# A change to a kernel

A Trainium2 kernel in raw Bass for eight cores. Each change is traced through the code before it is run; then its result is given, and at the end why.

## The inputs

From the reference program:

~~~python
kernel_name = 'mk_xattn_ffn_d2_seqx_r8_8f30dc'
~~~

The reference program's inputs, by name, type and shape, before any split over the cores:

~~~text
x: float32 [8, 128, 512]
ctx_4096: float32 [8, 128, 512]
mask_Bx1x4096_ff1: float32 [8, 1, 512]
mask_1x1xSxS2_ff0: float32 [1, 1, 128, 128]
L0_xattn_Wq: float32 [64, 128]
L0_xattn_bq: float32 [64]
L0_xattn_Wk: float32 [64, 128]
L0_xattn_bk: float32 [64]
L0_xattn_Wv: float32 [64, 128]
L0_xattn_bv: float32 [64]
L0_xattn_Wo: float32 [128, 64]
L0_xattn_bo: float32 [128]
L0_ffn_w_gate: float32 [1376, 512]
L0_ffn_w_up: float32 [1376, 512]
L0_ffn_w_down: float32 [512, 1376]
L1_xattn_Wq: float32 [4096, 512]
L1_xattn_Wk: float32 [1024, 512]
L1_xattn_Wv: float32 [1024, 512]
L1_xattn_Wo: float32 [512, 4096]
L1_xattn_q_norm_w: float32 [128]
L1_xattn_k_norm_w: float32 [128]
L1_ffn_w12: float32 [1024, 512]
L1_ffn_b12: float32 [1024]
L1_ffn_w3: float32 [512, 512]
L1_ffn_b3: float32 [512]
~~~

## The kernel

This version passes the check below. Parts that the changes do not touch are left out, as marked.

~~~python
from contextlib import ExitStack
import concourse.bass as bass
from concourse import mybir
F32 = mybir.dt.float32
FR = mybir.dt.float32r
ACT = mybir.ActivationFunctionType
ALU = mybir.AluOpType
AX_X = mybir.AxisListType.X
CORES = 8
P = 128
D = 512
KC = D // P
EPS = 1e-5
H0, DH0 = 8, 8
E0 = H0 * DH0
STACK = 32
NPATCH = D // P
MASKED = -1e30
KVH, GROUP, HD = 8, 4, 128
INTER = 1376
NBLK = -(-INTER // D)
LASTW = INTER - (NBLK - 1) * D
STREAM = (["k0", "k1", "v0", "g0", "u0", "g1", "u1", "d0", "g2", "u2", "d1", "d2", "v1", "q0", "q1"]
          + [n for g in range(2, KVH) for n in ([f"q{g}"] + [f"o{g - 3}"] * (g > 2))]
          + [f"o{g}" for g in range(KVH - 3, KVH)] + ["G", "U", "D"])
AT = {name: i for i, name in enumerate(STREAM)}
WHOLE = ("k0", "k1", "v0", "v1")
WIDTH = {"g2": LASTW, "u2": LASTW}
PARTS = {"d2": -(-LASTW // P)}
STAGES, SPLITS = 10, 4
UNSPLIT = WHOLE + ("g0", "u0", "q0", "G", "U", "D")
SPLIT = [n for n in STREAM if n not in UNSPLIT]
SPLIT_AT = {name: i for i, name in enumerate(SPLIT)}
SPLIT_PARTS = {name: 2 if name[0] == "o" else PARTS.get(name, KC) for name in SPLIT}
UNITS = [(name, a, min(a + 2, SPLIT_PARTS[name])) for name in SPLIT for a in range(0, SPLIT_PARTS[name], 2)]
def done_count(name, part=None):
    return max(i + 1 for i, (n, a, b) in enumerate(UNITS) if n == name and (part is None or a <= part < b))
def used(name):
    return AT[name] + 1
def turned_parts(n):
    return n + 1 + (n >= NBLK - 1)
DOWN = ["d0", "d1", "d2"]
GATE = ["g0", "g1", "g2"]
UP = ["u0", "u1", "u2"]
HALF = D // 2
BIAS_STEPS = (3, 4, 5)
STEPS = KVH + 3
AHEAD = (1, 1, 1, 2, 2, 2, 2, 1, 1, 0, 0)
def units_ahead(s):
    at = SPLIT_AT["q3"] + sum(AHEAD[:s])
    return sum(name in SPLIT[at:at + AHEAD[s]] for name, _, _ in UNITS)
def share(n, i, of):
    return n * (i + 1) // of - n * i // of
FILL = 16
def wait(eng, sem, value):
    if value > 0:
        eng.wait_ge(sem, value)
def build(nc, A, out):
    with ExitStack() as ctx:
        def alloc(stack):
            return lambda name, shape, dt=F32: stack.enter_context(nc.sbuf_tensor(name, shape, dt))
        ps = ctx.enter_context(nc.psum_tensor("ps", [P, 8, 512], F32))
        g_ = alloc(ctx)
        with nc.sbuf_tensor("stage", [P, STAGES, KC, D], F32) as stage:
# ... lines 65 to 68 left out
        xn = g_("xn", [P, D])
# ... lines 70 to 72 left out
        ctxT = g_("ctxT", [P, KC, P])
# ... lines 74 to 90 left out
        with ExitStack() as l0:
            a_ = alloc(l0)
            ctx_nat = a_("ctx_nat", [P, D])
            wst = a_("wst", [P, 4, P])
            stack_col = a_("stack_col", [P, 6])
            q_sel = a_("q_sel", [P, 1])
            q_bias = a_("q_bias", [P, 2])
            wv0 = a_("wv0", [P, E0])
            bv0 = a_("bv0", [P, E0])
            sel_f32 = a_("sel_f32", [2, STACK * 4])
            sel_rows = a_("sel_rows", [2, STACK * 4], FR)
            mask_row = a_("mask_row", [1, D])
            mask_step = a_("mask_step", [1, D])
            key_ones = a_("key_ones", [2, D])
            key_rows = a_("key_rows", [2, D], FR)
            q_stack = a_("q_stack", [P, 2, D])
            k_stack = a_("k_stack", [P, 2, D])
            v_aug = a_("v_aug", [P, NPATCH, H0, STACK])
            neg_pad = a_("neg_pad", [P, 2, 4, P])
            pT0 = a_("pT0", [P, 4, 2, 4, P])
            o_raw = a_("o_raw", [P, 2, 4, P])
            rden0 = a_("rden0", [P, 2, 4 * GROUP])
            o_tile = a_("o_tile", [P, NPATCH, E0])
            gel = a_("gel", [P, 2, P])
            gel_masked = a_("gel_masked", [P, 2, P])
            wo0 = a_("wo0", [P, 2, P])
            bo_row = a_("bo_row", [1, P])
            mask_g = a_("mask_g", [P, 2, P])
            zeros = a_("zeros", [P, D], mybir.dt.bfloat16)
        with ExitStack() as l1:
            a_ = alloc(l1)
# ... lines 122 to 144 left out
        names = """x_in wst_in early_in ctxT_in ctx_in value_in late_in att_in out_written
            ident_zero ident_ready const_ready zeros_ready
            chunk_used
            stats_ready mean_ready var_ready ln_rstd xn_ready ln_turned hT_ready hT_hi_ready hT_lo_ready hi_ready lo_ready q_eps_ready
            sel_zero sel_built sel_ready ones_built key_ready wst_ready q_sel_ready q_bias_ready mask_step_ready
            mask_ready factor_ready k_stack_done q_stack_done k_stack_ready q_stack_ready q_max_ready
            v0_done v0_ready vaug_zero vaug_ready neg_zero s0_done max0_ready max_turned st0_done exp0_ready pv0_done
            o_raw_ready o_raw_turned rden0_ready o0_ready oT0_done gelu_ready gel_ready wo0_done half0_ready x_ready
            k_copied v_copied ksq_ready ksum_ready kvar_ready krstd_ready knorm_ready kT_done kT_copied
            half_done silu_ready gated_ready g_turned gT_ready gT_hi_ready gT_lo_ready
            sq_ready qsum_ready qvar_ready rq_ready qnorm_ready q_turned qT_ready
            s_done masked_ready negmax_ready exp_ready rden_ready pn_ready p_turned pT_ready
            pv_done oT_ready oT_hi_ready oT_lo_ready
            bias_hi_ready bias_lo_ready""".split()
        S = {n: ctx.enter_context(nc.semaphore(n)) for n in names}
        w_in = [ctx.enter_context(nc.semaphore(f"w_in{i}")) for i in range(STAGES)]
        K0_BANK, Q0_BANK, V0_BANK = 4, 6, 3
        S_BANKS = 0, 2, 4, 2
        MAX_BANKS = 0, 2
        ST_BANKS = 0, 4, 2, 0
        PV0_BANKS, TURN0_BANKS = (4, 2), (5, 3)
        KV_BANKS = 6, 7, 6, 6
        LN_BANKS = 4, 5
        GT_BANK, DOWN_BANK = 6, 7
        KT_BANKS = 4, 5
        G1T_BANKS = 6, 4
        QT_BANK, S_BANK, PT_BANK, OT_BANK, WO_BANK = 2, 3, 4, 5, 6
        def pair_cols(q):
            return slice(2 * P * q, 2 * P * (q + 1))
        def tiles(bank):
            return ps[:, bank:bank + 2, :].rearrange("p a (s n) -> p a s n", n=P)
        def heads(bank, n=GROUP):
            return ps[:, bank].rearrange("p (h d) -> p h d", h=n)
        def slot_of(name):
            return AT[name] % STAGES
        def chunk_in(eng, name):
            eng.wait_ge(w_in[slot_of(name)], 16 * (AT[name] // STAGES + 1))
        block = ctx.enter_context(nc.Block())
        @block.sync
        def _(sp):
            sp.dma_start(x[:], A["x"]).then_inc(S["x_in"], 16)
            sp.dma_start(wst[:], A["wst"]).then_inc(S["wst_in"], 16)
            sp.dma_start(ctx_nat[:], A["ctx"]).then_inc(S["ctx_in"], 16)
            sp.dma_start(wv0[:], A["wv0"]).then_inc(S["ctx_in"], 16)
            sp.dma_start(bv0[:], A["bv0"].partition_broadcast(P)).then_inc(S["value_in"], 16)
            sp.dma_start(norm_w[:, 0:2], A["norm_w"]).then_inc(S["late_in"], 16)
            sp.dma_start(bo_row[:], A["bo0"].rearrange("d o -> o d")).then_inc(S["late_in"], 16)
            sp.dma_start(ctxT[:], A["ctxT"]).then_inc(S["ctxT_in"], 16)
            def chunk_load(c):
                name = STREAM[c]
                if c >= STAGES:
                    sp.wait_ge(S["chunk_used"], c - STAGES + 1)
                n, w = PARTS.get(name, KC), WIDTH.get(name, D)
                sp.dma_start(stage[:, slot_of(name), 0:n, :w], A["weights"][c, :, 0:n, :w])\
                  .then_inc(w_in[slot_of(name)], 16)
            for c in range(STAGES):
                chunk_load(c)
            for c in range(STAGES, len(STREAM)):
                if STREAM[c] == "q0":
                    sp.wait_ge(S["half0_ready"], 2)
                    sp.dma_start(mask1[:], A["mask1"]).then_inc(S["att_in"], 16)
                    sp.dma_start(bias_in[:], A["bias"]).then_inc(S["att_in"], 16)
                chunk_load(c)
            sp.wait_ge(S["x_ready"], 3)
            sp.dma_start(out, x[:]).then_inc(S["out_written"], 16)
            sp.wait_ge(S["out_written"], 16)
        @block.gpsimd
        def _(pool):
            V = nc.gpsimd
            V.memset(neghalf[:], -0.5).then_inc(S["const_ready"], 1)
            V.memset(zeros[:], 0.0).then_inc(S["zeros_ready"], 1)
            V.memset(key_ones[:], 1.0).then_inc(S["ones_built"], 1)
            V.memset(sel_f32[:], 0.0).then_inc(S["sel_zero"], 1)
            V.memset(ident[:], 0.0).then_inc(S["ident_zero"], 1)
            V.memset(ones[:], 1.0).then_inc(S["const_ready"], 1)
            V.memset(v_aug[:], 0.0).then_inc(S["vaug_zero"], 1)
            pool.wait_ge(S["sel_zero"], 1)
            V.affine_select(out=sel_f32[:].rearrange("p (h c) -> p h c", c=STACK),
                            in_=sel_f32[:].rearrange("p (h c) -> p h c", c=STACK),
                            compare_op=ALU.not_equal, fill=1.0, base=-3 * DH0,
                            pattern=[[0, 4], [1, STACK]], channel_multiplier=-1).then_inc(S["sel_built"], 1)
            pool.wait_ge(S["ident_zero"], 1)
            V.affine_select(out=ident[:], in_=ident[:], compare_op=ALU.not_equal, fill=1.0, base=0,
                            pattern=[[-1, P]], channel_multiplier=1).then_inc(S["ident_ready"], 1)
            def ln_power(i):
                pool.wait_ge(S["var_ready"], i + 1)
                V.tensor_tensor(rstd[:], vareps[:], neghalf[:, 0:1], ALU.pow).then_inc(S["ln_rstd"], 1)
            pool.wait_ge(S["const_ready"], 2)
            pool.wait_ge(S["wst_in"], 16)
            V.memset(wst[:].rearrange("p m (h c) -> p m h c", c=STACK)[:, 1::2, :, DH0:3 * DH0], 0.0)\
             .then_inc(S["wst_ready"], 1)
            ln_power(0)
            V.memset(neg_pad[:], 0.0).then_inc(S["neg_zero"], 1)
            pool.wait_ge(S["vaug_zero"], 1)
            V.memset(v_aug[:, :, :, DH0:DH0 + 1], 1.0).then_inc(S["vaug_ready"], 1)
            ln_power(1)
            pool.wait_ge(S["k_copied"], 2)
            V.tensor_tensor(k_norm[:], k_raw[:], k_raw[:], ALU.mult).then_inc(S["ksq_ready"], 1)
            pool.wait_ge(S["kvar_ready"], 1)
            V.tensor_tensor(krstd[:], kvar[:], neghalf[:], ALU.pow).then_inc(S["krstd_ready"], 1)
            pool.wait_ge(S["krstd_ready"], 1)
            V.tensor_tensor(k_norm[:], k_raw[:], krstd[:].unsqueeze(2).broadcast_to([P, KVH, HD]), ALU.mult)\
             .then_inc(S["knorm_ready"], 1)
            for s in range(STEPS):
                if s < KVH:
                    pool.wait_ge(S["qvar_ready"], s + 1)
                    V.tensor_tensor(rq[:], qvar[:], neghalf[:, 0:GROUP], ALU.pow).then_inc(S["rq_ready"], 1)
                if 1 <= s <= KVH:
                    g = s - 1
                    pool.wait_ge(S["rden_ready"], g + 1)
                    V.tensor_tensor(prob[:, g % 2], prob[:, g % 2],
                                    rden[:, g % 2].unsqueeze(2).broadcast_to([P, GROUP, P]), ALU.mult)\
                     .then_inc(S["pn_ready"], 1)
                if s in BIAS_STEPS:
                    i = BIAS_STEPS.index(s)
                    cols = slice(i * D, (i + 1) * D)
                    pool.wait_ge(S["bias_hi_ready"], i + 1)
                    V.tensor_tensor(bias_lo[:, cols], bias_in[:, cols], bias_hi[:, cols].bitcast(F32), ALU.subtract)\
                     .then_inc(S["bias_lo_ready"], 1)
            ln_power(3)
        @block.scalar
        def _(act):
            def copy(o, i):
                return nc.scalar.activation(o, i, ACT.Copy)
            high_units = iter(UNITS)
            def hi(n):
                for _ in range(n):
# ... lines 272 to 275 left out
                    s, w = SPLIT_AT[name] % SPLITS, WIDTH.get(name, D)
                    copy(w_hi[:, s, a:b, :w], stage[:, slot_of(name), a:b, :w]).then_inc(S["hi_ready"], 1)
            act.dma_start(mask_row[:], A["mask"]).then_inc(S["early_in"], 16)
            act.dma_start(stack_col[:], A["stack_col"]).then_inc(S["early_in"], 16)
            mask_pairs = A["mask"].rearrange("o (q a n) -> o a q n", q=2, a=2)
            act.dma_start(mask_g[0:E0], mask_pairs[0, 0].partition_broadcast(E0)).then_inc(S["late_in"], 16)
            act.dma_start(mask_g[E0:P], mask_pairs[0, 1].partition_broadcast(E0)).then_inc(S["late_in"], 16)
            act.dma_start(wo0[:], A["wo0"]).then_inc(S["late_in"], 16)
            act.wait_ge(S["sel_built"], 1)
            copy(sel_rows[:], sel_f32[:]).then_inc(S["sel_ready"], 1)
            act.wait_ge(S["ones_built"], 1)
            copy(key_rows[:], key_ones[:]).then_inc(S["key_ready"], 1)
            def q_evac(q):
                act.wait_ge(S["q_stack_done"], q + 1)
                for g in range(2):
                    nc.scalar.activation(q_stack[:, g, pair_cols(q)], ps[:, Q0_BANK + q, g * 2 * P:(g + 1) * 2 * P],
                                         ACT.Identity, bias=q_bias[:, g:g + 1]).then_inc(S["q_stack_ready"], 1)
            def kv_copy(i):
                act.wait_ge(S["chunk_used"], used(WHOLE[i]))
                dst = (k_raw, v)[i // 2][:, 4 * (i % 2):4 * (i % 2) + 4]
                copy(dst, heads(KV_BANKS[i])).then_inc(S[("k_copied", "v_copied")[i // 2]], 1)
            def exp0(u):
                act.wait_ge(S["st0_done"], u + 1)
                nc.scalar.activation(pT0[:, u], tiles(ST_BANKS[u]), ACT.Exp, scale=float(DH0) ** -0.5)\
                  .then_inc(S["exp0_ready"], 1)
            def gelu0(q):
                act.wait_ge(S["oT0_done"], q + 1)
                nc.scalar.activation(gel[:, q], ps[:, PV0_BANKS[q], 0:P], ACT.Gelu).then_inc(S["gelu_ready"], 1)
            act.wait_ge(S["q_bias_ready"], 1)
            q_evac(0)
            q_evac(1)
            for u in range(4):
                exp0(u)
            gelu0(0)
            gelu0(1)
            kv_copy(0)
            kv_copy(1)
            def ln_evac(i):
                for half in range(2):
                    act.wait_ge(S["ln_turned"], 2 * i - 1 + half)
                    copy(hT[:, 2 * half:2 * half + 2], heads(LN_BANKS[half])[:, 0:2]).then_inc(S["hT_ready"], 1)
                if i < 3:
                    act.wait_ge(S["hT_ready"], 2 * i)
                    copy(hT_hi[:], hT[:]).then_inc(S["hT_hi_ready"], 1)
# ... lines 320 to 396 left out
        def _(dve):
            V = nc.vector
# ... lines 399 to 406 left out
            def ln_low(i):
                dve.wait_ge(S["hT_hi_ready"], i)
                V.tensor_tensor(hT_lo[:], hT[:], hT_hi[:].bitcast(F32), ALU.subtract).then_inc(S["hT_lo_ready"], 1)
# ... lines 410 to 419 left out
            def stats_of(half=None):
                n = HALF
                src = x[:] if half is None else x[:, half * n:(half + 1) * n]
                V.bn_stats(stats[:, half or 0], src).then_inc(S["stats_ready"], 1)
            def mean_of(i, parts=1):
                dve.wait_ge(S["stats_ready"], i + 1 + (i >= 1))
                V.bn_aggr(meanvar[:], stats[:, 0:parts]).then_inc(S["mean_ready"], 1)
                dve.wait_ge(S["mean_ready"], i + 1)
            def variance(i):
                V.tensor_scalar(vareps[:], meanvar[:, 1:2], EPS, None, ALU.add).then_inc(S["var_ready"], 1)
            def normalize(i, parts=1):
                dve.wait_ge(S["ln_rstd"], 1 if i == 0 else 3)
                n = D // parts
                for h in range(parts):
                    V.tensor_scalar(xn[:, h * n:(h + 1) * n], x[:, h * n:(h + 1) * n], meanvar[:, 0:1], rstd[:],
                                    ALU.subtract, ALU.mult).then_inc(S["xn_ready"], 1)
            def center(i, parts=1):
                mean_of(i, parts)
                for half in range(2):
                    cols = slice(half * HALF, (half + 1) * HALF)
                    V.tensor_scalar(xn[:, cols], x[:, cols], meanvar[:, 0:1], None, ALU.subtract).then_inc(S["xn_ready"], 1)
                variance(i)
                if i == 2:
                    dve.wait_ge(S["var_ready"], i + 1)
                    V.tensor_scalar(q_eps[:], vareps[:], EPS, None, ALU.mult).then_inc(S["q_eps_ready"], 1)
            dve.wait_ge(S["early_in"], 32)
            V.tensor_scalar(mask_step[:], mask_row[:], 0.0, -MASKED, ALU.is_gt, ALU.mult).then_inc(S["mask_step_ready"], 1)
            V.scalar_tensor_tensor(q_sel[:], stack_col[:, 4:5], 1.0, stack_col[:, 5:6], ALU.add, ALU.add)\
             .then_inc(S["q_sel_ready"], 1)
            dve.wait_ge(S["mask_step_ready"], 1)
            dve.wait_ge(S["key_ready"], 1)
            V.tensor_scalar(key_rows[0:1, :], mask_step[:], MASKED, None, ALU.add).then_inc(S["mask_ready"], 1)
            dve.wait_ge(S["x_in"], 16)
            stats_of()
            mean_of(0)
            variance(0)
            dve.wait_ge(S["q_sel_ready"], 1)
            V.tensor_scalar(q_bias[:], stack_col[:, 1:4:2], q_sel[:], None, ALU.mult).then_inc(S["q_bias_ready"], 1)
            normalize(0, 2)
            def k_evac(q):
                dve.wait_ge(S["k_stack_done"], q + 1)
                V.tensor_tensor(k_stack[:, :, pair_cols(q)], ps[:, K0_BANK + q].rearrange("p (g n) -> p g n", g=2),
                                stack_col[:, 0:4:2].unsqueeze(2).broadcast_to([P, 2, 2 * P]), ALU.add)\
                 .then_inc(S["k_stack_ready"], 1)
            def max0(u):
                q, half = divmod(u, 2)
                dve.wait_ge(S["s0_done"], u + 1)
                V.tensor_reduce(neg_pad[:, q].rearrange("p s (h c) -> p h s c", c=STACK)
                                [:, 2 * half:2 * half + 2, :, 3 * DH0 + 1],
                                tiles(S_BANKS[u]), AX_X, ALU.max, negate=True).then_inc(S["max0_ready"], 1)
            def q_max(q):
                dve.wait_ge(S["max_turned"], q + 1)
                stack = q_stack[:, :, pair_cols(q)].rearrange("p g (s n) -> p s g n", n=P)
                V.tensor_tensor(stack, ps[:, MAX_BANKS[q]].rearrange("p (s g n) -> p s g n", s=2, g=2), stack, ALU.add)\
                 .then_inc(S["q_max_ready"], 1)
            def o_evac(q):
                dve.wait_ge(S["pv0_done"], q + 1)
                V.tensor_copy(o_raw[:, q], heads(PV0_BANKS[q])).then_inc(S["o_raw_ready"], 1)
            def out0(q):
                dve.wait_ge(S["o_raw_turned"], q + 1)
                o = ps[:, TURN0_BANKS[q]].rearrange("p (h c) -> p h c", c=STACK)
                V.reciprocal(rden0[:, q].unsqueeze(2), o[:, :, DH0:DH0 + 1]).then_inc(S["rden0_ready"], 1)
                dve.wait_ge(S["rden0_ready"], q + 1)
                V.tensor_tensor(o_tile[:, 2 * q:2 * q + 2].rearrange("p s (h e) -> p (s h) e", e=DH0), o[:, :, 0:DH0],
                                rden0[:, q].unsqueeze(2).broadcast_to([P, 4 * GROUP, DH0]), ALU.mult)\
                 .then_inc(S["o0_ready"], 1)
            def mask_gel(q):
                dve.wait_ge(S["gelu_ready"], q + 1)
                V.tensor_tensor(gel_masked[:, q], gel[:, q], mask_g[:, q], ALU.mult).then_inc(S["gel_ready"], 1)
            def add0(q):
                dve.wait_ge(S["wo0_done"], q + 1)
                V.tensor_tensor(x[:, pair_cols(q)], ps[:, TURN0_BANKS[q], 0:2 * P], x[:, pair_cols(q)], ALU.add)\
                 .then_inc(S["half0_ready"], 1)
                dve.wait_ge(S["half0_ready"], q + 1)
                stats_of(q)
            dve.wait_ge(S["vaug_ready"], 1)
            dve.wait_ge(S["value_in"], 16)
            dve.wait_ge(S["v0_done"], 1)
            V.tensor_tensor(v_aug[:, :, :, 0:DH0],
                            ps[:, V0_BANK, 0:NPATCH * E0].rearrange("p (s h e) -> p s h e", s=NPATCH, h=H0),
                            bv0[:].rearrange("p (h e) -> p h e", e=DH0).unsqueeze(1).broadcast_to([P, NPATCH, H0, DH0]),
                            ALU.add).then_inc(S["v0_ready"], 1)
            k_evac(0)
            k_evac(1)
            dve.wait_ge(S["neg_zero"], 1)
            max0(0)
            max0(1)
            dve.wait_ge(S["q_stack_ready"], 4)
            q_max(0)
            max0(2)
            max0(3)
            q_max(1)
            dve.wait_ge(S["late_in"], 16 * 5)
            V.tensor_scalar(norm_w[:, 2:3], norm_w[:, 0:1], norm_w[:, 1:2], float(HD) ** -0.5,
                            ALU.mult, ALU.mult).then_inc(S["factor_ready"], 1)
            o_evac(0)
            out0(0)
            o_evac(1)
            mask_gel(0)
            out0(1)
            add0(0)
            mask_gel(1)
            add0(1)
            def gate_up(n, bank, w=D):
                dve.wait_ge(S["silu_ready"], n + 1)
                dve.wait_ge(S["chunk_used"], used(UP[n]))
                wait(dve, S["g_turned"], n - 1)
                V.scalar_tensor_tensor(gated[:, n % 2, :w], ps[:, bank, :w], rstd[:], silu[:, n % 2, :w],
                                       ALU.mult, ALU.mult)\
                 .then_inc(S["gated_ready"], 1)
            def add_to_x(bank, last):
                dve.wait_ge(S["chunk_used"], used(last))
                V.tensor_tensor(x[:], x[:], ps[:, bank], ALU.add).then_inc(S["x_ready"], 1)
# ... lines 533 to 612 left out
        def _(pe):
            T = nc.tensor
# ... lines 615 to 630 left out
                return last
            def kv(name, p):
                i = WHOLE.index(name)
                if p == 0:
                    chunk_in(pe, name)
                    if i == 0:
                        pe.wait_ge(S["ctxT_in"], 16)
                        pe.wait_ge(S["q_stack_ready"], 2)
                    elif i == 1:
                        pe.wait_ge(S["q_stack_ready"], 4)
                    else:
                        pe.wait_ge(S[("k_copied", "v_copied")[i - 2]], 1)
                last = T.matmul(ps[:, KV_BANKS[i]], ctxT[:, p], stage[:, slot_of(name), p], start=p == 0, stop=p == KC - 1)
                if p == KC - 1:
                    last.then_inc(S["chunk_used"], 1)
            def turn(bank, src, n=KC, w=P):
                for k in range(n):
                    last = T.transpose(heads(bank)[:, k], src(k), ident[:])
                return last
            pe.wait_ge(S["ident_ready"], 1)
            pe.wait_ge(S["zeros_ready"], 1)
            def fill(bank, n):
                for _ in range(n):
                    T.matmul(ps[:, bank], zeros[:, 0:P], zeros[:], start=True, stop=True)
            fill(0, FILL)
            pe.wait_ge(S["ctx_in"], 32)
            for s in range(NPATCH):
                last = T.matmul(ps[:, V0_BANK, s * E0:(s + 1) * E0], ctx_nat[:, s * P:(s + 1) * P], wv0[:],
                                start=True, stop=True)
            last.then_inc(S["v0_done"], 1)
            def group(g):
                return slice(g * 2 * P, (g + 1) * 2 * P)
            def k_stacks(q):
                pe.wait_ge(S["xn_ready"], q + 1)
                for g in range(2):
                    T.matmul(ps[:, K0_BANK + q, group(g)], wst[:, 2 * g], xn[:, pair_cols(q)], start=g == 0, stop=False)
                pe.wait_ge(S["sel_ready"], 1)
                pe.wait_ge(S["mask_ready"], 1)
                for g in range(2):
                    last = T.matmul(ps[:, K0_BANK + q, group(g)], sel_rows[:], key_rows[:, pair_cols(q)],
                                    start=False, stop=g == 1)
                last.then_inc(S["k_stack_done"], 1)
            def q_stacks(q):
                pe.wait_ge(S["wst_ready"], 1)
                for g in range(2):
                    last = T.matmul(ps[:, Q0_BANK + q, group(g)], wst[:, 2 * g + 1], xn[:, pair_cols(q)],
                                    start=g == 0, stop=g == 1)
                last.then_inc(S["q_stack_done"], 1)
            def score_tiles(bank, u, turned):
                q, half = divmod(u, 2)
                for s in range(4):
                    patch, grp = 2 * q + s // 2, s % 2
                    for a in range(2):
                        h = 2 * half + a
                        rows = slice(STACK * h, STACK * h + STACK)
                        cols = slice(patch * P, patch * P + P)
                        qs, ks = q_stack[rows, grp, cols], k_stack[rows, grp, cols]
                        last = T.matmul(tiles(bank)[:, a, s], ks if turned else qs, qs if turned else ks,
                                        start=True, stop=True)
                return last
            def scores(u):
                q = u // 2
                pe.wait_ge(S["k_stack_ready"], (1, 1, 2, 2)[u])
                pe.wait_ge(S["q_stack_ready"], 2 * q + 2)
                if u == 1:
                    pe.wait_ge(S["v0_ready"], 1)
                if u == 3:
                    pe.wait_ge(S["max0_ready"], 2)
                score_tiles(S_BANKS[u], u, False).then_inc(S["s0_done"], 1)
            def turn_max(q):
                pe.wait_ge(S["max0_ready"], 2 * q + 2)
                for s in range(4):
                    last = T.transpose(heads(MAX_BANKS[q])[:, s], neg_pad[:, q, s], ident[:])
                last.then_inc(S["max_turned"], 1)
            def scores_turned(u):
                pe.wait_ge(S["q_max_ready"], u // 2 + 1)
                if u == 1:
                    pe.wait_ge(S["max0_ready"], 3)
                if u == 3:
                    pe.wait_ge(S["exp0_ready"], 1)
                score_tiles(ST_BANKS[u], u, True).then_inc(S["st0_done"], 1)
            def times_v0(q):
                pe.wait_ge(S["exp0_ready"], 2 * q + 2)
                for s in range(4):
                    for h in range(4):
                        half, a = divmod(h, 2)
                        last = T.matmul(heads(PV0_BANKS[q])[STACK * h:STACK * h + STACK, s],
                                        v_aug[:, 2 * q + s // 2, 4 * (s % 2) + h], pT0[:, 2 * q + half, a, s],
                                        start=True, stop=True)
                last.then_inc(S["pv0_done"], 1)
            def turn_raw(q):
                pe.wait_ge(S["o_raw_ready"], q + 1)
                turn(TURN0_BANKS[q], lambda s: o_raw[:, q, s]).then_inc(S["o_raw_turned"], 1)
            def turn_o0(q):
                pe.wait_ge(S["o0_ready"], q + 1)
                T.transpose(ps[:, PV0_BANKS[q], 0:P], o_tile[:, 2 * q:2 * q + 2].rearrange("p a e -> p (a e)"), ident[:])\
                 .then_inc(S["oT0_done"], 1)
            def bias_patches(q):
                pe.wait_ge(S["late_in"], 16 * 5)
                T.matmul(ps[:, TURN0_BANKS[q], 0:2 * P], bo_row[:], mask_row[:, pair_cols(q)], start=True, stop=False)
            def out_patches(q):
                pe.wait_ge(S["gel_ready"], q + 1)
                for a in range(2):
                    last = T.matmul(ps[:, TURN0_BANKS[q], a * P:(a + 1) * P], wo0[:, a], gel_masked[:, q],
                                    start=False, stop=a == 1)
                last.then_inc(S["wo0_done"], 1)
            k_stacks(0)
            q_stacks(0)
            k_stacks(1)
            scores(0)
            q_stacks(1)
            scores(1)
            fill(6, 4)
            scores(2)
            turn_max(0)
            scores(3)
            fill(7, 3)
            scores_turned(0)
            fill(7, 2)
            scores_turned(1)
            kv("k0", 0)
            turn_max(1)
            kv("k0", 1)
            times_v0(0)
            kv("k0", 2)
            scores_turned(2)
            scores_turned(3)
            turn_raw(0)
            kv("k0", 3)
            turn_o0(0)
            bias_patches(0)
            times_v0(1)
            kv("k1", 0)
            turn_raw(1)
            out_patches(0)
            kv("k1", 1)
            turn_o0(1)
            bias_patches(1)
            kv("k1", 2)
            out_patches(1)
            kv("k1", 3)
            for p in range(2):
                kv("v0", p)
            def ln_turn(i):
                for half in range(2):
                    pe.wait_ge(S["xn_ready"], 2 * i + 1 + half if i < 3 else 7)
                    turn(LN_BANKS[half], lambda k: xn[:, (2 * half + k) * P:(2 * half + k + 1) * P], 2)\
                        .then_inc(S["ln_turned"], 1)
            def ln_wait(i, k):
                pe.wait_ge(S["hT_ready"], 2 * i - 1 + k // 2)
# ... lines 781 to 788 left out
            def project(name, bank, parts=range(KC), start=True):
                w = WIDTH.get(name, D)
                for k in parts:
                    part(name, k, ps[:, bank, :w], token_rows(name, k), start and k == 0, k == KC - 1)
# ... lines 793 to 895 left out
            def half_down(j):
                pe.wait_ge(S["gT_ready"], j + 1)
                for k in range(2 * j, 2 * j + 2):
                    part("D", k, ps[:, DOWN_BANK], (gT[:, k],), False, k == KC - 1)
# ... lines 900 to 907 left out
def kernel(**inputs):
# ... lines 909 to 919 left out
    wst = np.zeros((P, 4, P), np.float32)
    stack_col = np.zeros((P, 6), np.float32)
# ... lines 922 to 932 left out
    wo0 = np.zeros((P, 2, P), np.float32)
    for n in range(2):
        wo0[E0 * n:E0 * n + E0, n] = a["L0_xattn_Wo"].T
    weights = np.zeros((len(STREAM), P, KC, D), np.float32)
    def put(name, w, row, col):
        block = w.T[row:row + D, col:col + D]
        for k in range(-(-block.shape[0] // P)):
            b = block[k * P:(k + 1) * P]
            weights[AT[name], :b.shape[0], k, :b.shape[1]] = b
# ... lines 942 to 970 left out
        ctx = a["ctx_4096"][b]
# ... lines 972 to 979 left out
    A = {n[3:]: nc.dram_tensor(n, v.shape, mybir.dt.from_np(v.dtype), kind="ExternalInput").ap()
         for n, v in feeds[0].items()}
    out = nc.dram_tensor("out_0", (P, D), F32, kind="ExternalOutput").ap()
# ... lines 983 to 986 left out
~~~

## The check

Each version is built for the chip and then run in the instruction-level simulator with its race detector on. The run must end, and the outputs must be finite and agree with the reference within bounds. A version can fail by a data race, a semaphore race, a deadlock, NaN or inf, wrong values, a read of memory that it has not written, or a refusal by the build. The simulator fills memory that was never written with NaN and refuses most reads of bytes that still belong to an earlier tile. The race detector takes semaphore waits and drains, with what follows from them, as order. Queue order serves between TensorE's matmuls and transposes, except in the row-tile case below; on another engine it does not order a compute instruction's write after an earlier compute instruction's read, whatever the distance. It also counts as data races, when nothing orders them, two engines on one PSUM bank and 32-partition quadrant, reads included; two matmuls from different row tiles of one tiling mode into one bank and quadrant; and two Pool instructions in which different Q7 cores both read or both write the same 16 partitions, the cores being counted from each operand's start partition. A wait on an engine's compute instruction covers its earlier compute instructions. Most reads of SBUF or PSUM bytes last written under another tensor's name are refused, padding included.

## Change 1, to the kernel above

~~~diff
--- before.py
+++ after.py
@@ -51,7 +51,7 @@
     return sum(name in SPLIT[at:at + AHEAD[s]] for name, _, _ in UNITS)
 def share(n, i, of):
     return n * (i + 1) // of - n * i // of
-FILL = 16
+FILL = 13
 def wait(eng, sem, value):
     if value > 0:
         eng.wait_ge(sem, value)
@@ -93,8 +93,8 @@
             ctx_nat = a_("ctx_nat", [P, D])
             wst = a_("wst", [P, 4, P])
             stack_col = a_("stack_col", [P, 6])
-            q_sel = a_("q_sel", [P, 1])
-            q_bias = a_("q_bias", [P, 2])
+            lo_bias = a_("lo_bias", [P, 2, 2])
+            neg_hi = a_("neg_hi", [P, 2, 2, 2, 2 * P], FR)
             wv0 = a_("wv0", [P, E0])
             bv0 = a_("bv0", [P, E0])
             sel_f32 = a_("sel_f32", [2, STACK * 4])
@@ -103,8 +103,8 @@
             mask_step = a_("mask_step", [1, D])
             key_ones = a_("key_ones", [2, D])
             key_rows = a_("key_rows", [2, D], FR)
-            q_stack = a_("q_stack", [P, 2, D])
-            k_stack = a_("k_stack", [P, 2, D])
+            q_stack = a_("q_stack", [P, 2, D], FR)
+            k_stack = a_("k_stack", [P, 2, D], FR)
             v_aug = a_("v_aug", [P, NPATCH, H0, STACK])
             neg_pad = a_("neg_pad", [P, 2, 4, P])
             pT0 = a_("pT0", [P, 4, 2, 4, P])
@@ -112,10 +112,10 @@
             rden0 = a_("rden0", [P, 2, 4 * GROUP])
             o_tile = a_("o_tile", [P, NPATCH, E0])
             gel = a_("gel", [P, 2, P])
-            gel_masked = a_("gel_masked", [P, 2, P])
+            out_masked = a_("out_masked", [P, 2, 2 * P])
             wo0 = a_("wo0", [P, 2, P])
-            bo_row = a_("bo_row", [1, P])
-            mask_g = a_("mask_g", [P, 2, P])
+            bo_col = a_("bo_col", [P, 1])
+            mask_b = a_("mask_b", [P, D])
             zeros = a_("zeros", [P, D], mybir.dt.bfloat16)
         with ExitStack() as l1:
             a_ = alloc(l1)
@@ -146,10 +146,10 @@
             ident_zero ident_ready const_ready zeros_ready
             chunk_used
             stats_ready mean_ready var_ready ln_rstd xn_ready ln_turned hT_ready hT_hi_ready hT_lo_ready hi_ready lo_ready q_eps_ready
-            sel_zero sel_built sel_ready ones_built key_ready wst_ready q_sel_ready q_bias_ready mask_step_ready
-            mask_ready factor_ready k_stack_done q_stack_done k_stack_ready q_stack_ready q_max_ready
+            sel_zero sel_built sel_ready ones_built key_ready lo_bias_ready mask_step_ready
+            mask_ready factor_ready neg_hi_ready k_stack_done q_stack_done k_stack_ready q_stack_ready q_max_ready
             v0_done v0_ready vaug_zero vaug_ready neg_zero s0_done max0_ready max_turned st0_done exp0_ready pv0_done
-            o_raw_ready o_raw_turned rden0_ready o0_ready oT0_done gelu_ready gel_ready wo0_done half0_ready x_ready
+            o_raw_ready o_raw_turned rden0_ready o0_ready oT0_done gelu_ready wo0_done out_masked_ready half0_ready x_ready
             k_copied v_copied ksq_ready ksum_ready kvar_ready krstd_ready knorm_ready kT_done kT_copied
             half_done silu_ready gated_ready g_turned gT_ready gT_hi_ready gT_lo_ready
             sq_ready qsum_ready qvar_ready rq_ready qnorm_ready q_turned qT_ready
@@ -157,13 +157,14 @@
             pv_done oT_ready oT_hi_ready oT_lo_ready
             bias_hi_ready bias_lo_ready""".split()
         S = {n: ctx.enter_context(nc.semaphore(n)) for n in names}
+        k0_in = [ctx.enter_context(nc.semaphore(f"k0_in{p}")) for p in range(KC)]
         w_in = [ctx.enter_context(nc.semaphore(f"w_in{i}")) for i in range(STAGES)]
         K0_BANK, Q0_BANK, V0_BANK = 4, 6, 3
         S_BANKS = 0, 2, 4, 2
         MAX_BANKS = 0, 2
         ST_BANKS = 0, 4, 2, 0
         PV0_BANKS, TURN0_BANKS = (4, 2), (5, 3)
-        KV_BANKS = 6, 7, 6, 6
+        KV_BANKS = 7, 6, 7, 6
         LN_BANKS = 4, 5
         GT_BANK, DOWN_BANK = 6, 7
         KT_BANKS = 4, 5
@@ -178,7 +179,7 @@
         def slot_of(name):
             return AT[name] % STAGES
         def chunk_in(eng, name):
-            eng.wait_ge(w_in[slot_of(name)], 16 * (AT[name] // STAGES + 1))
+            eng.wait_ge(w_in[slot_of(name)], 16 * (AT[name] // STAGES + (slot_of(name) > 0)))
         block = ctx.enter_context(nc.Block())
         @block.sync
         def _(sp):
@@ -186,10 +187,14 @@
             sp.dma_start(wst[:], A["wst"]).then_inc(S["wst_in"], 16)
             sp.dma_start(ctx_nat[:], A["ctx"]).then_inc(S["ctx_in"], 16)
             sp.dma_start(wv0[:], A["wv0"]).then_inc(S["ctx_in"], 16)
+            sp.dma_start(ctxT[:], A["ctxT"]).then_inc(S["ctxT_in"], 16)
+            for p in range(KC):
+                sp.dma_start(stage[:, 0, p], A["weights"][0, :, p]).then_inc(k0_in[p], 16)
             sp.dma_start(bv0[:], A["bv0"].partition_broadcast(P)).then_inc(S["value_in"], 16)
+            sp.dma_start(mask_b[:], A["mask"].partition_broadcast(P)).then_inc(S["late_in"], 16)
+            sp.dma_start(wo0[:], A["wo0"]).then_inc(S["late_in"], 16)
+            sp.dma_start(bo_col[:], A["bo0"]).then_inc(S["late_in"], 16)
             sp.dma_start(norm_w[:, 0:2], A["norm_w"]).then_inc(S["late_in"], 16)
-            sp.dma_start(bo_row[:], A["bo0"].rearrange("d o -> o d")).then_inc(S["late_in"], 16)
-            sp.dma_start(ctxT[:], A["ctxT"]).then_inc(S["ctxT_in"], 16)
             def chunk_load(c):
                 name = STREAM[c]
                 if c >= STAGES:
@@ -197,7 +202,7 @@
                 n, w = PARTS.get(name, KC), WIDTH.get(name, D)
                 sp.dma_start(stage[:, slot_of(name), 0:n, :w], A["weights"][c, :, 0:n, :w])\
                   .then_inc(w_in[slot_of(name)], 16)
-            for c in range(STAGES):
+            for c in range(1, STAGES):
                 chunk_load(c)
             for c in range(STAGES, len(STREAM)):
                 if STREAM[c] == "q0":
@@ -211,13 +216,14 @@
         @block.gpsimd
         def _(pool):
             V = nc.gpsimd
+            V.memset(zeros[:], 0.0).then_inc(S["zeros_ready"], 1)
             V.memset(neghalf[:], -0.5).then_inc(S["const_ready"], 1)
-            V.memset(zeros[:], 0.0).then_inc(S["zeros_ready"], 1)
             V.memset(key_ones[:], 1.0).then_inc(S["ones_built"], 1)
             V.memset(sel_f32[:], 0.0).then_inc(S["sel_zero"], 1)
             V.memset(ident[:], 0.0).then_inc(S["ident_zero"], 1)
             V.memset(ones[:], 1.0).then_inc(S["const_ready"], 1)
             V.memset(v_aug[:], 0.0).then_inc(S["vaug_zero"], 1)
+            V.memset(neg_pad[:], 0.0).then_inc(S["neg_zero"], 1)
             pool.wait_ge(S["sel_zero"], 1)
             V.affine_select(out=sel_f32[:].rearrange("p (h c) -> p h c", c=STACK),
                             in_=sel_f32[:].rearrange("p (h c) -> p h c", c=STACK),
@@ -230,13 +236,9 @@
                 pool.wait_ge(S["var_ready"], i + 1)
                 V.tensor_tensor(rstd[:], vareps[:], neghalf[:, 0:1], ALU.pow).then_inc(S["ln_rstd"], 1)
             pool.wait_ge(S["const_ready"], 2)
-            pool.wait_ge(S["wst_in"], 16)
-            V.memset(wst[:].rearrange("p m (h c) -> p m h c", c=STACK)[:, 1::2, :, DH0:3 * DH0], 0.0)\
-             .then_inc(S["wst_ready"], 1)
-            ln_power(0)
-            V.memset(neg_pad[:], 0.0).then_inc(S["neg_zero"], 1)
             pool.wait_ge(S["vaug_zero"], 1)
             V.memset(v_aug[:, :, :, DH0:DH0 + 1], 1.0).then_inc(S["vaug_ready"], 1)
+            ln_power(0)
             ln_power(1)
             pool.wait_ge(S["k_copied"], 2)
             V.tensor_tensor(k_norm[:], k_raw[:], k_raw[:], ALU.mult).then_inc(S["ksq_ready"], 1)
@@ -277,19 +279,17 @@
                     copy(w_hi[:, s, a:b, :w], stage[:, slot_of(name), a:b, :w]).then_inc(S["hi_ready"], 1)
             act.dma_start(mask_row[:], A["mask"]).then_inc(S["early_in"], 16)
             act.dma_start(stack_col[:], A["stack_col"]).then_inc(S["early_in"], 16)
-            mask_pairs = A["mask"].rearrange("o (q a n) -> o a q n", q=2, a=2)
-            act.dma_start(mask_g[0:E0], mask_pairs[0, 0].partition_broadcast(E0)).then_inc(S["late_in"], 16)
-            act.dma_start(mask_g[E0:P], mask_pairs[0, 1].partition_broadcast(E0)).then_inc(S["late_in"], 16)
-            act.dma_start(wo0[:], A["wo0"]).then_inc(S["late_in"], 16)
             act.wait_ge(S["sel_built"], 1)
             copy(sel_rows[:], sel_f32[:]).then_inc(S["sel_ready"], 1)
             act.wait_ge(S["ones_built"], 1)
             copy(key_rows[:], key_ones[:]).then_inc(S["key_ready"], 1)
-            def q_evac(q):
-                act.wait_ge(S["q_stack_done"], q + 1)
+            def stack_high(q, m):
+                bank, sel = ((K0_BANK, 5), (Q0_BANK, 4))[m]
+                act.wait_ge(S[("k_stack_done", "q_stack_done")[m]], q + 1)
                 for g in range(2):
-                    nc.scalar.activation(q_stack[:, g, pair_cols(q)], ps[:, Q0_BANK + q, g * 2 * P:(g + 1) * 2 * P],
-                                         ACT.Identity, bias=q_bias[:, g:g + 1]).then_inc(S["q_stack_ready"], 1)
+                    nc.scalar.activation(neg_hi[:, q, m, g], ps[:, bank + q * (m == 0), g * 2 * P:(g + 1) * 2 * P],
+                                         ACT.Identity, bias=lo_bias[:, m, g:g + 1], scale=stack_col[:, sel:sel + 1])\
+                      .then_inc(S["neg_hi_ready"], 1)
             def kv_copy(i):
                 act.wait_ge(S["chunk_used"], used(WHOLE[i]))
                 dst = (k_raw, v)[i // 2][:, 4 * (i % 2):4 * (i % 2) + 4]
@@ -301,14 +301,15 @@
             def gelu0(q):
                 act.wait_ge(S["oT0_done"], q + 1)
                 nc.scalar.activation(gel[:, q], ps[:, PV0_BANKS[q], 0:P], ACT.Gelu).then_inc(S["gelu_ready"], 1)
-            act.wait_ge(S["q_bias_ready"], 1)
-            q_evac(0)
-            q_evac(1)
+            act.wait_ge(S["lo_bias_ready"], 2)
+            for q in range(2):
+                stack_high(q, 0)
+                stack_high(q, 1)
             for u in range(4):
                 exp0(u)
+            kv_copy(0)
             gelu0(0)
             gelu0(1)
-            kv_copy(0)
             kv_copy(1)
             def ln_evac(i):
                 for half in range(2):
@@ -442,25 +443,26 @@
                 if i == 2:
                     dve.wait_ge(S["var_ready"], i + 1)
                     V.tensor_scalar(q_eps[:], vareps[:], EPS, None, ALU.mult).then_inc(S["q_eps_ready"], 1)
-            dve.wait_ge(S["early_in"], 32)
-            V.tensor_scalar(mask_step[:], mask_row[:], 0.0, -MASKED, ALU.is_gt, ALU.mult).then_inc(S["mask_step_ready"], 1)
-            V.scalar_tensor_tensor(q_sel[:], stack_col[:, 4:5], 1.0, stack_col[:, 5:6], ALU.add, ALU.add)\
-             .then_inc(S["q_sel_ready"], 1)
-            dve.wait_ge(S["mask_step_ready"], 1)
-            dve.wait_ge(S["key_ready"], 1)
-            V.tensor_scalar(key_rows[0:1, :], mask_step[:], MASKED, None, ALU.add).then_inc(S["mask_ready"], 1)
             dve.wait_ge(S["x_in"], 16)
             stats_of()
             mean_of(0)
             variance(0)
-            dve.wait_ge(S["q_sel_ready"], 1)
-            V.tensor_scalar(q_bias[:], stack_col[:, 1:4:2], q_sel[:], None, ALU.mult).then_inc(S["q_bias_ready"], 1)
+            dve.wait_ge(S["early_in"], 32)
+            V.tensor_scalar(mask_step[:], mask_row[:], 0.0, -MASKED, ALU.is_gt, ALU.mult).then_inc(S["mask_step_ready"], 1)
+            for m, sel in ((0, 5), (1, 4)):
+                V.tensor_scalar(lo_bias[:, m], stack_col[:, m:4:2], stack_col[:, sel:sel + 1], None, ALU.mult)\
+                 .then_inc(S["lo_bias_ready"], 1)
             normalize(0, 2)
-            def k_evac(q):
-                dve.wait_ge(S["k_stack_done"], q + 1)
-                V.tensor_tensor(k_stack[:, :, pair_cols(q)], ps[:, K0_BANK + q].rearrange("p (g n) -> p g n", g=2),
-                                stack_col[:, 0:4:2].unsqueeze(2).broadcast_to([P, 2, 2 * P]), ALU.add)\
-                 .then_inc(S["k_stack_ready"], 1)
+            dve.wait_ge(S["mask_step_ready"], 1)
+            dve.wait_ge(S["key_ready"], 1)
+            V.tensor_scalar(key_rows[0:1, :], mask_step[:], MASKED, None, ALU.add).then_inc(S["mask_ready"], 1)
+            def stack_rest(q, m):
+                bank, dst = ((K0_BANK + q, k_stack), (Q0_BANK, q_stack))[m]
+                dve.wait_ge(S["neg_hi_ready"], 4 * q + 2 * m + 2)
+                for g in range(2):
+                    V.scalar_tensor_tensor(dst[:, g, pair_cols(q)], ps[:, bank, g * 2 * P:(g + 1) * 2 * P],
+                                           stack_col[:, 2 * g + m:2 * g + m + 1], neg_hi[:, q, m, g].bitcast(F32),
+                                           ALU.add, ALU.add).then_inc(S[("k_stack_ready", "q_stack_ready")[m]], 1)
             def max0(u):
                 q, half = divmod(u, 2)
                 dve.wait_ge(S["s0_done"], u + 1)
@@ -470,7 +472,8 @@
             def q_max(q):
                 dve.wait_ge(S["max_turned"], q + 1)
                 stack = q_stack[:, :, pair_cols(q)].rearrange("p g (s n) -> p s g n", n=P)
-                V.tensor_tensor(stack, ps[:, MAX_BANKS[q]].rearrange("p (s g n) -> p s g n", s=2, g=2), stack, ALU.add)\
+                V.tensor_tensor(stack, ps[:, MAX_BANKS[q]].rearrange("p (s g n) -> p s g n", s=2, g=2),
+                                stack.bitcast(F32), ALU.add)\
                  .then_inc(S["q_max_ready"], 1)
             def o_evac(q):
                 dve.wait_ge(S["pv0_done"], q + 1)
@@ -483,15 +486,17 @@
                 V.tensor_tensor(o_tile[:, 2 * q:2 * q + 2].rearrange("p s (h e) -> p (s h) e", e=DH0), o[:, :, 0:DH0],
                                 rden0[:, q].unsqueeze(2).broadcast_to([P, 4 * GROUP, DH0]), ALU.mult)\
                  .then_inc(S["o0_ready"], 1)
-            def mask_gel(q):
-                dve.wait_ge(S["gelu_ready"], q + 1)
-                V.tensor_tensor(gel_masked[:, q], gel[:, q], mask_g[:, q], ALU.mult).then_inc(S["gel_ready"], 1)
             def add0(q):
                 dve.wait_ge(S["wo0_done"], q + 1)
-                V.tensor_tensor(x[:, pair_cols(q)], ps[:, TURN0_BANKS[q], 0:2 * P], x[:, pair_cols(q)], ALU.add)\
+                V.scalar_tensor_tensor(out_masked[:, q], ps[:, TURN0_BANKS[q], 0:2 * P], bo_col[:], mask_b[:, pair_cols(q)],
+                                       ALU.add, ALU.mult).then_inc(S["out_masked_ready"], 1)
+                dve.wait_ge(S["out_masked_ready"], q + 1)
+                V.tensor_tensor(x[:, pair_cols(q)], out_masked[:, q], x[:, pair_cols(q)], ALU.add)\
                  .then_inc(S["half0_ready"], 1)
                 dve.wait_ge(S["half0_ready"], q + 1)
                 stats_of(q)
+            stack_rest(0, 0)
+            stack_rest(0, 1)
             dve.wait_ge(S["vaug_ready"], 1)
             dve.wait_ge(S["value_in"], 16)
             dve.wait_ge(S["v0_done"], 1)
@@ -499,26 +504,23 @@
                             ps[:, V0_BANK, 0:NPATCH * E0].rearrange("p (s h e) -> p s h e", s=NPATCH, h=H0),
                             bv0[:].rearrange("p (h e) -> p h e", e=DH0).unsqueeze(1).broadcast_to([P, NPATCH, H0, DH0]),
                             ALU.add).then_inc(S["v0_ready"], 1)
-            k_evac(0)
-            k_evac(1)
             dve.wait_ge(S["neg_zero"], 1)
             max0(0)
+            stack_rest(1, 0)
             max0(1)
-            dve.wait_ge(S["q_stack_ready"], 4)
+            stack_rest(1, 1)
             q_max(0)
             max0(2)
             max0(3)
             q_max(1)
-            dve.wait_ge(S["late_in"], 16 * 5)
+            dve.wait_ge(S["late_in"], 16 * 4)
             V.tensor_scalar(norm_w[:, 2:3], norm_w[:, 0:1], norm_w[:, 1:2], float(HD) ** -0.5,
                             ALU.mult, ALU.mult).then_inc(S["factor_ready"], 1)
             o_evac(0)
             out0(0)
             o_evac(1)
-            mask_gel(0)
             out0(1)
             add0(0)
-            mask_gel(1)
             add0(1)
             def gate_up(n, bank, w=D):
                 dve.wait_ge(S["silu_ready"], n + 1)
@@ -631,12 +633,12 @@
                 return last
             def kv(name, p):
                 i = WHOLE.index(name)
-                if p == 0:
+                if i == 0:
+                    pe.wait_ge(S["ctxT_in"], 16)
+                    pe.wait_ge(k0_in[p], 16)
+                elif p == 0:
                     chunk_in(pe, name)
-                    if i == 0:
-                        pe.wait_ge(S["ctxT_in"], 16)
-                        pe.wait_ge(S["q_stack_ready"], 2)
-                    elif i == 1:
+                    if i == 1:
                         pe.wait_ge(S["q_stack_ready"], 4)
                     else:
                         pe.wait_ge(S[("k_copied", "v_copied")[i - 2]], 1)
@@ -647,20 +649,21 @@
                 for k in range(n):
                     last = T.transpose(heads(bank)[:, k], src(k), ident[:])
                 return last
-            pe.wait_ge(S["ident_ready"], 1)
             pe.wait_ge(S["zeros_ready"], 1)
             def fill(bank, n):
                 for _ in range(n):
                     T.matmul(ps[:, bank], zeros[:, 0:P], zeros[:], start=True, stop=True)
             fill(0, FILL)
-            pe.wait_ge(S["ctx_in"], 32)
-            for s in range(NPATCH):
-                last = T.matmul(ps[:, V0_BANK, s * E0:(s + 1) * E0], ctx_nat[:, s * P:(s + 1) * P], wv0[:],
-                                start=True, stop=True)
-            last.then_inc(S["v0_done"], 1)
+            def values():
+                pe.wait_ge(S["ctx_in"], 32)
+                for n in range(NPATCH):
+                    last = T.matmul(ps[:, V0_BANK, n * E0:(n + 1) * E0], ctx_nat[:, n * P:(n + 1) * P], wv0[:],
+                                    start=True, stop=True)
+                last.then_inc(S["v0_done"], 1)
             def group(g):
                 return slice(g * 2 * P, (g + 1) * 2 * P)
             def k_stacks(q):
+                pe.wait_ge(S["wst_in"], 16)
                 pe.wait_ge(S["xn_ready"], q + 1)
                 for g in range(2):
                     T.matmul(ps[:, K0_BANK + q, group(g)], wst[:, 2 * g], xn[:, pair_cols(q)], start=g == 0, stop=False)
@@ -671,9 +674,9 @@
                                     start=False, stop=g == 1)
                 last.then_inc(S["k_stack_done"], 1)
             def q_stacks(q):
-                pe.wait_ge(S["wst_ready"], 1)
+                wait(pe, S["q_stack_ready"], 2 * q)
                 for g in range(2):
-                    last = T.matmul(ps[:, Q0_BANK + q, group(g)], wst[:, 2 * g + 1], xn[:, pair_cols(q)],
+                    last = T.matmul(ps[:, Q0_BANK, group(g)], wst[:, 2 * g + 1], xn[:, pair_cols(q)],
                                     start=g == 0, stop=g == 1)
                 last.then_inc(S["q_stack_done"], 1)
             def score_tiles(bank, u, turned):
@@ -690,7 +693,7 @@
                 return last
             def scores(u):
                 q = u // 2
-                pe.wait_ge(S["k_stack_ready"], (1, 1, 2, 2)[u])
+                pe.wait_ge(S["k_stack_ready"], 2 * q + 2)
                 pe.wait_ge(S["q_stack_ready"], 2 * q + 2)
                 if u == 1:
                     pe.wait_ge(S["v0_ready"], 1)
@@ -698,6 +701,7 @@
                     pe.wait_ge(S["max0_ready"], 2)
                 score_tiles(S_BANKS[u], u, False).then_inc(S["s0_done"], 1)
             def turn_max(q):
+                pe.wait_ge(S["ident_ready"], 1)
                 pe.wait_ge(S["max0_ready"], 2 * q + 2)
                 for s in range(4):
                     last = T.transpose(heads(MAX_BANKS[q])[:, s], neg_pad[:, q, s], ident[:])
@@ -725,52 +729,46 @@
                 pe.wait_ge(S["o0_ready"], q + 1)
                 T.transpose(ps[:, PV0_BANKS[q], 0:P], o_tile[:, 2 * q:2 * q + 2].rearrange("p a e -> p (a e)"), ident[:])\
                  .then_inc(S["oT0_done"], 1)
-            def bias_patches(q):
-                pe.wait_ge(S["late_in"], 16 * 5)
-                T.matmul(ps[:, TURN0_BANKS[q], 0:2 * P], bo_row[:], mask_row[:, pair_cols(q)], start=True, stop=False)
             def out_patches(q):
-                pe.wait_ge(S["gel_ready"], q + 1)
+                pe.wait_ge(S["late_in"], 16 * 4)
+                pe.wait_ge(S["gelu_ready"], q + 1)
                 for a in range(2):
-                    last = T.matmul(ps[:, TURN0_BANKS[q], a * P:(a + 1) * P], wo0[:, a], gel_masked[:, q],
-                                    start=False, stop=a == 1)
+                    last = T.matmul(ps[:, TURN0_BANKS[q], a * P:(a + 1) * P], wo0[:, a], gel[:, q],
+                                    start=True, stop=True)
                 last.then_inc(S["wo0_done"], 1)
             k_stacks(0)
             q_stacks(0)
+            values()
             k_stacks(1)
             scores(0)
             q_stacks(1)
             scores(1)
-            fill(6, 4)
+            kv("k0", 0)
+            kv("k0", 1)
+            turn_max(0)
             scores(2)
-            turn_max(0)
             scores(3)
-            fill(7, 3)
             scores_turned(0)
-            fill(7, 2)
             scores_turned(1)
-            kv("k0", 0)
+            kv("k0", 2)
             turn_max(1)
-            kv("k0", 1)
+            kv("k0", 3)
             times_v0(0)
-            kv("k0", 2)
             scores_turned(2)
             scores_turned(3)
+            kv("k1", 0)
             turn_raw(0)
-            kv("k0", 3)
+            kv("k1", 1)
             turn_o0(0)
-            bias_patches(0)
             times_v0(1)
-            kv("k1", 0)
+            kv("k1", 2)
             turn_raw(1)
             out_patches(0)
-            kv("k1", 1)
+            kv("k1", 3)
             turn_o0(1)
-            bias_patches(1)
-            kv("k1", 2)
+            kv("v0", 0)
             out_patches(1)
-            kv("k1", 3)
-            for p in range(2):
-                kv("v0", p)
+            kv("v0", 1)
             def ln_turn(i):
                 for half in range(2):
                     pe.wait_ge(S["xn_ready"], 2 * i + 1 + half if i < 3 else 7)
~~~

### Trace

**Step 1, the hunks in order.**
- `FILL` goes from 16 to 13.
- SBUF: `q_sel`, `q_bias`, `gel_masked`, `bo_row` and `mask_g` go. `lo_bias`, `neg_hi`, `out_masked`, `bo_col` and `mask_b` arrive. `q_stack` and `k_stack` become FR.
- Semaphores: `neg_hi_ready`, `lo_bias_ready`, `out_masked_ready` and four `k0_in` arrive; `wst_ready`, `gel_ready` and the two q ones go.
- `KV_BANKS` becomes 7, 6, 7, 6, and `chunk_in` counts slot 0 differently.
- Sync: k0 arrives in four DMAs; `late_in` now has four.
- Pool: `neg_pad` is cleared early and the `wst` memset is removed.
- ACT: `stack_high` replaces `q_evac`; `kv_copy(0)` moves before the gelus.
- DVE: setup reordered, `stack_rest` replaces `k_evac`, `add0` masks the output.
- PE: `values()`, later ident wait, one Q0 bank, bias matmul removed, new order.

**Step 2, fill and setup.** Does the first fill read unready data? It reads only `zeros`, guarded by `zeros_ready`, and writes bank 0. `ident` is first used in `turn_max(0)`, which has `pe.wait_ge(S["ident_ready"], 1)`; later transposes follow it on PE. Pool's `ln_power(0)` still follows `const_ready` 2 and `var_ready` 1. DVE waits for `neg_zero` before `max0(0)`, and for `vaug_ready` before writing `v_aug`.

**Step 3, the removed `wst` memset.** It zeroed q columns 8 to 23 of each 32. The old `q_sel` = 1 + col4 + col5 was the matching bias mask, which fits col4 and col5 being -1 on separate 8-row blocks. Now on such a row `neg_hi` = round(-(q+b)), and `stack_rest` gives (q+b)+neg_hi, the low part; elsewhere `neg_hi` is 0 and the stack holds the rounded high part. With q low on one block and k low on the other, the three blocks give hi·hi plus two cross terms. The host lines filling `wst` and `stack_col` are left out; the printed forms agree with this split. Row 24 keeps the mask (-1e30 or 0 on the k side). Row 25 holds -max, whose FR rounding is the same for all keys of a query and cancels in the softmax.

**Step 4, `lo_bias` and operands.** `stack_col[:, m:4:2]` is columns 0,2 for k and 1,3 for q, matching `2*g+m`. DVE waits `early_in` 32; ACT waits `lo_bias_ready` 2, which also covers its `stack_col` scale read. ACTIVATE takes pointer scale and bias, as the Trainium skill's ScalarE page states. In `stack_rest` just one tensor is in PSUM, so the VectorE one-PSUM-input rule of the PSUM page holds. The score matmuls have FR on both operands, each written as FR.

**Step 5, counts and banks of the split.** Could ACT and DVE meet on a bank?
- `stack_high(0,0)` reads bank 4 and brings `neg_hi_ready` to 2; `stack_rest(0,0)` waits 2.
- (0,1): bank 6, count 4, wait 4.
- (1,0): bank 5, count 6, wait 6.
- (1,1): bank 6 again, count 8, wait 8.

`q_stacks(1)` rewrites bank 6 only after `q_stack_ready` 2, both halves of `stack_rest(0,1)`. That settles the bank conflict. k and q counts end at 4 each, as `2 * q + 2` expects.

**Step 6, score order.** `scores(0)` uses banks 0,1; `scores(1)` banks 2,3 after `v0_ready` frees bank 3. `turn_max(0)` uses bank 0 after `max0_ready` 2. `scores(2)` uses banks 4,5 after k count 4, so both K evacuations are over. `scores(3)` reuses 2,3 after `max0_ready` 2. For different row tiles in one bank: `scores_turned(1)` follows `max0_ready` 3, `scores_turned(2)` follows `q_max_ready` 2, `scores_turned(3)` follows `exp0_ready` 1. Each passes through a reader that waited for the older matmuls.

Is there a cycle? DVE runs `max0(0)`, `stack_rest(1,0)`, `max0(1)`, `stack_rest(1,1)`. PE has issued `q_stacks(1)` and `scores(1)` before `turn_max(0)` asks for `max0_ready` 2, so none closes.

`q_max` reads `q_stack` that DVE itself wrote. A same-engine read after write needs more than DRAIN. The wait on `max_turned` q+1 supplies it, since PE waited for `q_stack_ready` before the scores that precede `turn_max(q)`.

**Step 7, k0, k1, v0.** k0 parts wait `ctxT_in` and their own `k0_in[p]`, into untouched bank 7. k1 goes to bank 6 after `q_stack_ready` 4. v0 goes to bank 7 after `k_copied` 1, whose `kv_copy(0)` reads bank 7. v1 goes to bank 6 after `v_copied` 1, which on ACT follows `kv_copy(1)`. `kv_copy(0)` sits after `exp0(3)`; PE asks for `k_copied` only at `kv("v0", 0)`, long after `scores_turned(3)`, so that wait can be met.

Slot 0: the first `w_in[0]` load is chunk 10, and `16 * (10 // 10 + 0)` is 16; chunk 20 gives 32. Slot 3, chunk 3 gives 16 as before. The four early DMAs each have their own semaphore, and chunk 10 waits `chunk_used` 1.

`DOWN_BANK` is 7, now also v0's bank. `down`, `turn_gated` and any later fills are left out. The printed `GT_BANK` puts gated transposes on bank 6, v0's former bank, and d0 needs those transposes, but the exact wait is not visible.

**Step 8, the output.** `out_patches` starts each half of the bank with `start=True`; nothing accumulates, and `first_mm` clears bits, not data, by the PSUM page, so half 0 survives. `add0` computes (out + bo)·mask, equal to the old wo·(gel·mask) + bo·mask. `bo_col` is one value per output row, matching A["bo0"] as "d o". `late_in` has four DMAs and waits for 64 on PE and DVE. `out_masked` is read after its own wait. The `bank 5` and `bank 3` reuse follows `o0_ready` through `turn_o0`.

A question stays on `A["mask"].partition_broadcast(P)`. A["mask"] has a leading "o" of 1, and the old code indexed it away before broadcasting. Whether a size-1 middle dim is refused is builder behaviour not shown.

**Step 9, space and aliasing.** `neg_hi` adds 8192 bytes, `out_masked` and `mask_b` about 1 KiB each, minus 512. The total cannot be formed, as `l1` and the globals are left out. `l1` may reuse `l0` bytes at shifted places; its early writers are not all printed.

**Step 10, weighing.** No printed line yields a fault. The riskiest new access is `stack_rest(1,1)` on shared bank 6, closed by `dve.wait_ge(S["neg_hi_ready"], 4 * q + 2 * m + 2)` and the `q_stack_ready` wait in `q_stacks`. The remaining doubts are bank 7 in unseen lines, the shifted aliasing and the mask broadcast shape. The forecast is a pass.

Verdict before the run: it passes the check (chance of passing: 71 in 100).

### Result

The version passed the check. It also gave the right result on a Trainium2 chip.

## Why change 1 passed

A near version failed with a data race:

~~~text
PsumBankConflict: PSUM bank conflict (core 0): DVE READ(ps) and the earlier Activation READ(ps) both use PSUM bank 4, partitions 0-31, and nothing orders them: the earlier instruction is Activation instruction #6 and engine DVE is only synchronized with Activation instructions through #5.
Prior Instruction I-207 : ACT Activation out=[dt.float32r@neg_hi_set+256:[[2048, 128], [1, 256]]] in=[dt.float32@ps_set+2304:[[4096, 128], [1, 256]], dt.float32@lo_bias_set+1:[[4, 128], [1, 1]], dt.float32@stack_col_set+5:[[6, 128], [1, 1]], 0] func=ActivationFunctionType.Identity  update:S[neg_hi_ready]++1
[cut]
~~~

From that version to this one:

~~~diff
--- before.py
+++ after.py
@@ -459,6 +459,6 @@
             def stack_rest(q, m):
                 bank, dst = ((K0_BANK + q, k_stack), (Q0_BANK, q_stack))[m]
+                dve.wait_ge(S["neg_hi_ready"], 4 * q + 2 * m + 2)
                 for g in range(2):
-                    dve.wait_ge(S["neg_hi_ready"], 4 * q + 2 * m + g + 1)
                     V.scalar_tensor_tensor(dst[:, g, pair_cols(q)], ps[:, bank, g * 2 * P:(g + 1) * 2 * P],
                                            stack_col[:, 2 * g + m:2 * g + m + 1], neg_hi[:, q, m, g].bitcast(F32),
~~~

The easiest break is in the split of `stack_high` and `stack_rest`. For each stack, ACT reads one PSUM bank twice (`g` = 0 and 1, adjacent 256-column groups) to write `neg_hi`, and DVE then reads the same bank. Disjoint columns give no protection: the Trainium skill's PSUM page says two engines on one bank and quadrant collide, reads against reads included, and the message reports exactly a READ against a READ.

The passing line `dve.wait_ge(S["neg_hi_ready"], 4 * q + 2 * m + 2)` stands before the `g` loop, so DVE starts only after both ACT reads of that bank have completed: counts 2, 4, 6, 8 over the four stacks.

The near version waited inside the loop for `4 * q + 2 * m + g + 1`, which is 1 for the first trip. That covers the operand `neg_hi[:, q, m, 0]` but not ACT's second read. Its message names ACT's I-207, writing `neg_hi_set+256` from `ps_set+2304`, which is 4 × 512 + 256: the `g` = 1 group of bank 4. DVE was ordered only through Activation #5, so #6 was open. The DVE instruction is not printed; likely it is the first one of `stack_rest(0, 0)`.

Bank 6 is shared by both q stacks. There `wait(pe, S["q_stack_ready"], 2 * q)` also holds `q_stacks(1)` until both DVE reads are done.

The trace in hindsight. Step 9's "about 1 KiB each" holds only as growth over the removed `gel_masked` and `mask_g`: `out_masked` and `mask_b` each take 2 KiB per partition. Step 5 decided it: it recounts the waits 2, 4, 6 and 8 against the increments and closes the ACT and DVE meeting on banks 4, 5 and 6. Step 10 ranks `stack_rest(1,1)` as riskiest; the near run was caught at bank 4, in the first stack, but the same wait line closes both.

Steps 3, 7, 8 and 9 left doubts on unprinted lines: the host fill of `wst` and `stack_col`, later users of bank 7, the shape of `A["mask"]` in the broadcast, and reuse of `l0` bytes by `l1`. The simulator pass settles these for the checker, and the right result on the chip agrees; the lines themselves stay unseen.

To carry over. When two engines take turns reading one PSUM bank in pieces, check that the second engine waits for the first engine's last access to that bank and quadrant, and not only for the piece it uses as an operand.
